# A change to a kernel

A Trainium2 kernel in raw Bass. Each change is traced through the code before it is run; then its result is given, and at the end why.

## The inputs

From the reference program:

~~~python
kernel_name = 'mk_dlrm_tower_d1_rec_r8_28fd13'
~~~

The reference program's inputs, by name, type and shape:

~~~text
r_dense_output: float32 [2048, 128]
ids: int32 [2048, 26]
tbl_0: float32 [12500, 128]
tbl_1: float32 [1250, 128]
tbl_2: float32 [1000, 128]
tbl_3: float32 [125000, 128]
tbl_4: float32 [1250, 128]
tbl_5: float32 [12500, 128]
tbl_6: float32 [12500, 128]
tbl_7: float32 [12500, 128]
tbl_8: float32 [12500, 128]
tbl_9: float32 [1250, 128]
tbl_10: float32 [12500, 128]
tbl_11: float32 [1250, 128]
tbl_12: float32 [12500, 128]
tbl_13: float32 [1250, 128]
tbl_14: float32 [12500, 128]
tbl_15: float32 [1250, 128]
tbl_16: float32 [1000, 128]
tbl_17: float32 [1000, 128]
tbl_18: float32 [1000, 128]
tbl_19: float32 [1250, 128]
tbl_20: float32 [1250, 128]
tbl_21: float32 [1250, 128]
tbl_22: float32 [1250, 128]
tbl_23: float32 [1250, 128]
tbl_24: float32 [1000, 128]
tbl_25: float32 [1000, 128]
W_top1: float32 [607, 512]
b_top1: float32 [512]
W_top2: float32 [512, 256]
b_top2: float32 [256]
W_top3: float32 [256, 1]
~~~

## The kernel

This version passes the check below. Lines that stand in the diff are not repeated here, as marked.

~~~python
from contextlib import ExitStack
import concourse.bass as bass
# ... lines 3 to 28 stand in the diff
GRAM_COLS = JH * NEIGHBOURS
GRAM_ROWS = (JH - 1) * SLOT_PITCH + NEIGHBOURS
HALF_ROWS = JH * SLOT_PITCH
GRAMS_PER_BANK = 8
GBANKS = GROUPS // GRAMS_PER_BANK
H1, H2 = 512, 256
M1, M2 = H1 // 128, H2 // 128
TBANKS = 3
COLUMN_GROUPS = [(g - 2, g) for g in range(NEIGHBOURS, 2, -3)] + [(1, 2)]
RTILES = 3
GROUP_ROWS = [last + (last in (23, 17)) for _, last in COLUMN_GROUPS]
# ... lines 40 to 48 stand in the diff
            return ctx.enter_context(nc.sbuf_tensor(name, shape, dt))
        def sem(name):
            return ctx.enter_context(nc.semaphore(name))
        index = sbuf("index", [128, 2 * PAIRS, NGATHER], i32)
        rows = [sbuf(f"rows{u}", [128, NGATHER, D], f32) for u in range(2)]
# ... lines 54 to 64 stand in the diff
        w1d = sbuf("w1d", [128, H1], f32)
        w2s = sbuf("w2s", [128, M1, H2], f32)
        w3s = sbuf("w3s", [128, M2], f32)
        b1s = sbuf("b1s", [128, M1], f32)
        b2s = sbuf("b2s", [128, M2], f32)
        hidden1 = sbuf("hidden1", [128, M1, PAIR], f32)
        hidden2 = sbuf("hidden2", [128, M2, PAIR], f32)
        y_row = sbuf("y_row", [1, PAIR], f32)
        ones = sbuf("ones", [128, 1], f32)
# ... lines 74 to 80 stand in the diff
        row_number = ctx.enter_context(nc.psum_tensor("row_number", [128, 512], f32))
        first_products = row_number[:, 256:256 + PAIR]
        products = hidden2[:, 0, :]
        h1_bank = [x_bank, g_bank]
# ... lines 85 to 95 stand in the diff
            begin = sum(n for n in KT_OF if n < kt)
            return row_number[0:KROWS, begin:begin + kt]
        index_loaded = [sem("index_loaded_first"), sem("index_loaded_rest")]
        gathered = [[sem(f"gathered{u}_{g}") for g in range(NGRP)] for u in range(2)]
        ids_loaded = [sem(f"ids_loaded{i}") for i in range(len(ID_PARTS))]
# ... lines 101 to 108 stand in the diff
        cleared = sem("cleared")
        w1d_ready = sem("w1d_ready")
# ... lines 111 to 116 stand in the diff
        dense_placed = sem("dense_placed")
        transposed = sem("transposed")
        transpose_copied = sem("transpose_copied")
        gram_done = sem("gram_done")
        gram_copied = [sem("gram_copied_dve"), sem("gram_copied_act")]
        z_shifted = sem("z_shifted")
        z_half_shifted = [sem(f"z_half_shifted{u}") for u in range(2)]
        z_half_shifted_by_pool = sem("z_half_shifted_by_pool")
        h1_summed = sem("h1_summed")
        h1_ready = sem("h1_ready")
        h2_summed = sem("h2_summed")
        h2_ready = sem("h2_ready")
        first_products_made = sem("first_products_made")
        products_made = sem("products_made")
        y_summed = sem("y_summed")
        y_copied = sem("y_copied")
        y_stored = sem("y_stored")
# ... lines 134 to 141 stand in the diff
                "p (t j g) -> p j g t", t=GRAMS_PER_BANK, j=JH)
            col = GRAMS_PER_BANK * i
            return (bank[SLOT_PITCH * j:SLOT_PITCH * j + NEIGHBOURS, j % JH, :, :],
                    blocks[0:NEIGHBOURS, :, u, j, col:col + GRAMS_PER_BANK])
        first_row = [sum(GROUP_ROWS[:c]) for c in range(SHIFTS)]
        def packed_rows(c, begin, end):
            lo, hi = COLUMN_GROUPS[c]
            return (z[first_row[c]:first_row[c] + GROUP_ROWS[c], 0:hi - lo + 1, begin:end, :, :],
                    blocks[0:GROUP_ROWS[c], lo - 1:hi, begin:end, :, :])
        @block.sync
        def _(sp):
            def load_ids(pair, part):
                begin, end = (PAIR * k for k in ID_PARTS[part])
                sp.dma_start(ids[:, begin:end], ids_onehot[bass.ds(pair, 1), begin:end].broadcast_to([128, end - begin])
                             ).then_inc(ids_loaded[part], 16)
            def load_all_ids(pair):
                for part in range(len(ids_loaded)):
                    load_ids(pair, part)
            def value(x):
                return x if isinstance(x, int) else sp.snap(x)
            sp.dma_start(index[:, 0:1, :], ids_gather[:, 0:1, :]).then_inc(index_loaded[0], 16)
            load_ids(0, 0)
            sp.dma_start(row_idx[0:KROWS, :], row_index).then_inc(row_idx_loaded, 16)
            load_ids(0, 1)
# ... lines 166 to 187 stand in the diff
            sp.dma_start(w3s[:, :], w3).then_inc(tail_weights_loaded, 16)
            sp.dma_start(b1s[:, :], b1).then_inc(tail_weights_loaded, 16)
            sp.dma_start(b2s[:, :], b2).then_inc(tail_weights_loaded, 16)
            def store_y(begin, made):
                sp.wait_ge(y_copied, made)
                sp.dma_start(y_out[bass.ds(begin, PAIR), :].rearrange("(a n) o -> a (n o)", a=1),
                             y_row[:, :]).then_inc(y_stored, 16)
# ... lines 195 to 201 stand in the diff
                sp.wait_ge(gram_copied[1], copied)
# ... lines 203 to 219 stand in the diff
            sp.wait_ge(gram_copied[0], 2 * GBANKS * PAIRS)
            sp.wait_ge(gram_copied[1], 2 * GBANKS * PAIRS)
            for c in range(SHIFTS - POOL_SHIFTS):
                place, source = packed_rows(c, 1, 2)
                sp.dma_start(place, source).then_inc(z_half_shifted[1], 16)
            store_y((last - 1) * PAIR, last)
            store_y(last * PAIR, PAIRS + 1)
            sp.wait_ge(y_stored, 16 * (PAIRS + 1))
        @block.gpsimd
        def _(pool):
            for tile in range(2 * PAIRS):
# ... lines 231 to 239 stand in the diff
                            in_offset=bass.IndirectOffsetOnAxis(ap=index[:, tile, n:n + 1], axis=0)
                        ).then_inc(gathered[u][g], 16)
            pool.wait_ge(gram_copied[0], 2 * GBANKS * PAIRS)
            pool.wait_ge(gram_copied[1], 2 * GBANKS * PAIRS)
            for c in range(SHIFTS - POOL_SHIFTS, SHIFTS):
                place, source = packed_rows(c, 1, 2)
                pool.dma_start(place, source).then_inc(z_half_shifted_by_pool, 16)
        @block.vector
        def _(dve):
            dve.memset(features[:, :, :, FEATURES:SLOT_PITCH], 0.0).then_inc(cleared, 1)
            dve.memset(z[:, :, :, :, :], 0.0).then_inc(cleared, 1)
            dve.memset(ones[:, :], 1.0).then_inc(cleared, 1)
            dve.wait_ge(row_idx_loaded, 16)
            dve.tensor_copy(row_number[0:KROWS, 0:sum(KT_OF)], row_idx[0:KROWS, :]).then_inc(row_number_ready, 1)
# ... lines 254 to 268 stand in the diff
                    numbers(KTS[k]).unsqueeze(2).broadcast_to([KROWS, KTS[k], PAIR]),
                    ALU.is_equal).then_inc(onehot_made, 1)
            def copy_blocks(s, u, first):
                if u == 0 and not first:
                    dve.wait_ge(z_shifted, 16 * SHIFTS * s)
                for i in range(GBANKS):
                    dve.wait_ge(gram_done, 2 * GBANKS * s + GBANKS * u + i + 1)
                    for j in range(J // 2):
                        source, place = bank_blocks(u, i, j)
                        last_copy = dve.tensor_copy(place, source)
                    last_copy.then_inc(gram_copied[0], 1)
            def multiply_outputs(n):
                dve.wait_ge(h2_ready, M2 * n + 1)
                dve.tensor_scalar(first_products, hidden2[:, 0, :], w3s[:, 0:1], None,
                                  ALU.mult).then_inc(first_products_made, 1)
                dve.wait_ge(h2_ready, M2 * (n + 1))
                dve.wait_ge(first_products_made, n + 1)
# ... lines 286 to 301 stand in the diff
                    dve.tensor_tensor(w1d[:, :], w1ab[:, 0, :], w1ab[:, 1, :], ALU.add).then_inc(w1d_ready, 1)
            for k in range(ONEHOT_SLOTS):
                make_onehot(0, k, True)
# ... lines 305 to 330 stand in the diff
                                   ACT.Copy).then_inc(transpose_copied, 1)
            def copy_blocks(s, u, first):
                if u == 0 and not first:
                    act.wait_ge(z_shifted, 16 * SHIFTS * s)
                for i in range(GBANKS):
                    act.wait_ge(gram_done, 2 * GBANKS * s + GBANKS * u + i + 1)
                    for j in range(J // 2, J):
                        source, place = bank_blocks(u, i, j)
                        last_copy = act.activation(place, source, ACT.Copy)
                    last_copy.then_inc(gram_copied[1], 1)
            def relu1(s, quarters, n=PAIR, bank=x_bank[::-1]):
                for m in quarters:
                    act.wait_ge(h1_summed, M1 * s + m + 1)
                    act.activation(hidden1[:, m, 0:n], bank[m % 2][:, 0:n], ACT.Relu,
                                   bias=b1s[:, m:m + 1]).then_inc(h1_ready, 1)
            def relu2(s, halves=range(M2), n=PAIR, bank=x_bank[::-1]):
                for m in halves:
                    act.wait_ge(h2_summed, M2 * s + m + 1)
                    if m == 0 and not (isinstance(s, int) and s == 0):
                        act.wait_ge(y_summed, s)
                    act.activation(hidden2[:, m, 0:n], bank[m][:, 0:n], ACT.Relu,
                                   bias=b2s[:, m:m + 1]).then_inc(h2_ready, 1)
            def y_tiles(begin, end):
                return y_row[:, :].rearrange("a (j u t) -> a u j t", j=J, u=2)[:, begin:end, :, :]
            def unit_cols(cols):
                return cols.rearrange("a (u j t) -> a u j t", j=J, t=GROUPS)
            def copy_y(s):
                act.wait_ge(y_summed, s + 1)
# ... lines 359 to 377 stand in the diff
                copy_blocks(s, 0, first)
                if not first:
                    relu1(s - 1, range(1, M1))
# ... lines 381 to 391 stand in the diff
                if not last:
                    fill_features(s + 1)
                if first:
# ... lines 395 to 407 stand in the diff
                act.wait_ge(y_summed, PAIRS + u)
                act.wait_ge(y_stored, 16 * PAIRS)
                act.activation(y_tiles(u, u + 1), unit_cols(y_bank[u]), ACT.Copy).then_inc(y_copied, 1)
            relu1(PAIRS - 1, range(M1), TILE, h1_bank[0])
            relu2(PAIRS - 1, range(M2), TILE, h2_bank)
            relu1(PAIRS, range(M1), TILE, h1_bank[1])
            copy_y_tile(0)
            relu2(PAIRS, range(M2), TILE, h2_bank)
            copy_y_tile(1)
# ... lines 417 to 454 stand in the diff
                    if not (first and n < 2):
                        pe.wait_ge(gram_copied[0], 2 * GBANKS * s + n - 1)
                        pe.wait_ge(gram_copied[1], 2 * GBANKS * s + n - 1)
                    for t in range(GRAMS_PER_BANK):
                        for h in range(HALVES):
                            p = J * (GRAMS_PER_BANK * i + t) + JH * h
                            last_mm = pe.matmul(
                                g_bank[i % 2][HALF_ROWS * h:HALF_ROWS * h + GRAM_ROWS,
                                              GRAM_COLS * t:GRAM_COLS * (t + 1)],
                                features[:, u, p:p + JH, :].rearrange("d j f -> d (j f)")[:, 0:GRAM_ROWS],
                                features[:, u, p:p + JH, 1:FEATURES], start=True, stop=True)
                    last_mm.then_inc(gram_done, 1)
            def h1_sum(m, u):
                return x_bank[(m + 1) % 2][:, 0:PAIR] if u is None else h1_bank[u][m % 2][:, 0:TILE]
# ... lines 469 to 479 stand in the diff
                if m == 0:
                    if u is None:
                        pe.wait_ge(z_shifted, 16 * SHIFTS * (n + 1))
                    else:
                        pe.wait_ge(z_half_shifted[u], 16 * (SHIFTS - u * POOL_SHIFTS))
                    if u == 1:
                        pe.wait_ge(z_half_shifted_by_pool, 16 * POOL_SHIFTS)
                for r in range(RTILES):
                    last_mm = pe.matmul(h1_sum(m, u), w1z[0:ZROWS, r, 128 * m:128 * (m + 1)],
                                        z[0:ZROWS, r, begin:end, :, :], start=False, stop=r == RTILES - 1)
                last_mm.then_inc(h1_summed, 1)
            def layer1(n, quarters, u=None):
                for m in quarters:
                    if m >= 2:
                        layer1_dense(n, m, u)
                    layer1_interactions(n, m, u)
            def layer2(n, m, width=PAIR, bank=x_bank[::-1]):
                for k in range(M1):
                    if m == 0:
                        pe.wait_ge(h1_ready, M1 * n + max(k + 1, M1 - 1))
                    last_mm = pe.matmul(bank[m][:, 0:width], w2s[:, k, 128 * m:128 * (m + 1)],
                                        hidden1[:, k, 0:width], start=k == 0, stop=k == M1 - 1)
                last_mm.then_inc(h2_summed, 1)
            def layer3(n):
                pe.wait_ge(products_made, n + 1)
                pe.matmul(x_bank[1][0:1, 0:PAIR], ones[:, :], products[:, :], start=True, stop=True
                          ).then_inc(y_summed, 1)
            def layer3_of_tile(n, out):
                for k in range(M2):
                    pe.wait_ge(h2_ready, M2 * n + k + 1)
                    last_mm = pe.matmul(out, w3s[:, k:k + 1], hidden2[:, k, 0:TILE], start=k == 0, stop=k == M2 - 1)
# ... lines 511 to 517 stand in the diff
                if not first:
                    layer1_dense(s - 1, 1)
                    layer1(s - 1, range(1, M1))
# ... lines 521 to 531 stand in the diff
                if last:
# ... lines 533 to 539 stand in the diff
                    pe.wait_ge(tail_weights_loaded, 64)
            pe.wait_ge(cleared, 3)
            fill_features(0, True)
            over_pairs(pe, step)
            for u in range(2):
                if u == 1:
                    pe.wait_ge(gram_copied[0], 2 * GBANKS * PAIRS)
                    pe.wait_ge(gram_copied[1], 2 * GBANKS * PAIRS)
                layer1_dense(PAIRS - 1 + u, 0, u)
                if u == 0:
                    pe.wait_ge(y_copied, PAIRS - 1)
                layer1_dense(PAIRS - 1 + u, 1, u)
                layer1(PAIRS - 1 + u, range(M1), u)
                if u == 1:
                    layer3_of_tile(PAIRS - 1, y_bank[0])
                for m in range(M2):
                    layer2(PAIRS - 1 + u, m, TILE, h2_bank)
            layer3_of_tile(PAIRS, y_bank[1])
def pair_weight_rows():
    feature = (0,) + tuple(f + 1 for f in GATHER_FIELDS) + tuple(f + 1 for f in ONEHOT_FIELDS)
    at = []
    for (lo, hi), group_rows in zip(COLUMN_GROUPS, GROUP_ROWS):
        for left in range(group_rows):
            line = []
            for right in range(lo, lo + RTILES):
                if left < right <= hi:
                    a, b = sorted((feature[left], feature[right]))
                    line.append(D + a * (2 * FEATURES - a - 1) // 2 + b - a - 1)
                else:
                    line.append(-1)
            at.append(line)
    return at
def kernel(**inputs):
# ... lines 573 to 579 stand in the diff
    w_pairs[at >= 0] = w1[at[at >= 0]]
# ... lines 581 to 588 stand in the diff
                                     for kt in KT_OF], axis=1),
        "w_pairs": w_pairs,
        "w_dense": np.stack([w1[:D], w1[-D:]]),
        "b1": np.asarray(inputs["b_top1"]).reshape(M1, 128).T,
        "w2": np.asarray(inputs["W_top2"]),
        "b2": np.asarray(inputs["b_top2"]).reshape(M2, 128).T,
# ... lines 595 to 600 stand in the diff
    ap = {name: nc.dram_tensor(name, a.shape, mybir.dt.from_np(a.dtype), kind="ExternalInput").ap()
          for name, a in arrays.items()}
    y = nc.dram_tensor("y", (BATCH, 1), mybir.dt.float32, kind="ExternalOutput").ap()
    build(nc, ap["ids_gather"], ap["ids_onehot"], ap["dense_t"], [ap[f"tbl_{f}"] for f in range(FIELDS)],
          ap["identity"], ap["row_index"], ap["w_pairs"], ap["w_dense"], ap["b1"], ap["w2"],
          ap["b2"], ap["w3"], y)
    return run_bass_kernel_spmd(nc, [arrays], core_ids=[0]).results[0]["y"]
~~~

## The check

Each version is built for the chip and then run in the instruction-level simulator with its race detector on. The run must end, and the outputs must be finite and agree with the reference within bounds. A version can fail by a data race, a semaphore race, a deadlock, NaN or inf, wrong values, a read of memory that it has not written, or a refusal by the build. The simulator fills memory that was never written with NaN and refuses most reads of bytes that still belong to an earlier tile.

## Change 1, to the kernel above

~~~diff
--- before.py
+++ after.py
@@ -3,26 +3,31 @@
 from concourse import mybir
 BATCH, FIELDS, D = 2048, 26, 128
 ONEHOT_FIELDS = (1, 2, 16, 4, 17, 18, 9, 24, 25)
-TABLE_ROWS = (1250, 1000, 1000) * 3
-GATHER_FIELDS = tuple(f for f in range(FIELDS) if f not in ONEHOT_FIELDS)
+EXTRA_FIELD = 11
+TABLE_FIELDS = ONEHOT_FIELDS + (EXTRA_FIELD,)
+TABLE_ROWS = (1250, 1000, 1000) * 3 + (1250,)
+GATHER_FIELDS = tuple(f for f in range(FIELDS) if f not in TABLE_FIELDS) + (EXTRA_FIELD,)
 K1H, NGATHER = len(ONEHOT_FIELDS), len(GATHER_FIELDS)
+NTABLES = len(TABLE_FIELDS)
 FEATURES = FIELDS + 1
 SLOT_PITCH = 32
 TILE, PAIR = 128, 256
 PAIRS = BATCH // PAIR
+FIRST_EXTRA = PAIRS - 2
 J = 4
 GROUPS = TILE // J
 GROUP_AT = (0, 4, 8, 12, 16, 17)
 GRP = 4
 NGRP = len(GROUP_AT) - 1
-KROWS = 125
-EVEN_ROWS = KROWS // 16 * 16
-KTS = tuple(n // KROWS for n in TABLE_ROWS)
+KROWS = 128
+KTS = tuple(-(-n // KROWS) for n in TABLE_ROWS)
 KT_OF = sorted(set(KTS))
 KT_MAX = max(KTS)
 ONEHOT_SLOTS = 3
-ID_PARTS = ((0, 1), (1, 3), (3, 6), (6, 9))
+ID_PARTS = ((0, 1), (1, 3), (3, 6), (6, 10))
 RAW_SLOTS = 5
+SPLIT_BY_PE = (4, 6, 8)
+EARLY = 2
 NEIGHBOURS = FEATURES - 1
 HALVES = 2
 JH = J // HALVES
@@ -40,9 +45,19 @@
 ZROWS = sum(GROUP_ROWS)
 SHIFTS = len(COLUMN_GROUPS)
 POOL_SHIFTS = 4
+def is_extra(s):
+    return isinstance(s, int) and s >= FIRST_EXTRA
+def lookups(s):
+    return K1H + is_extra(s)
+def lookups_before(s):
+    return (K1H + 1) * s - FIRST_EXTRA if is_extra(s) else K1H * s
+def groups(s):
+    return NGRP - is_extra(s)
+def groups_before(s, u):
+    return (NGRP - 1) * (2 * s + u) + 2 * FIRST_EXTRA if is_extra(s) else NGRP * (2 * s + u)
 def build(nc, ids_gather, ids_onehot, dense_t, tables, identity, row_index,
           w_pairs, w_dense, b1, w2, b2, w3, y_out):
-    f32, f32r, i32 = mybir.dt.float32, mybir.dt.float32r, mybir.dt.int32
+    f32, f32r, i32, i16 = mybir.dt.float32, mybir.dt.float32r, mybir.dt.int32, mybir.dt.int16
     ALU, ACT = mybir.AluOpType, mybir.ActivationFunctionType
     with ExitStack() as ctx:
         def sbuf(name, shape, dt):
@@ -54,11 +69,12 @@
         features = sbuf("features", [128, 2, TILE, SLOT_PITCH], f32)
         blocks = sbuf("blocks", [128, NEIGHBOURS, 2, J, GROUPS], f32)
         z = sbuf("z", [128, RTILES, 2, J, GROUPS], f32)
-        dense = sbuf("dense", [128, BATCH], f32)
-        table_hi = [sbuf(f"table_hi{k}", [128, KTS[k], D], f32r) for k in range(K1H)]
-        table_lo = [sbuf(f"table_lo{k}", [128, KTS[k], D], f32r) for k in range(K1H)]
+        dense_feature = sbuf("dense_feature", [128, PAIR], f32)
+        dense = sbuf("dense", [128, PAIR], f32)
+        table_hi = [sbuf(f"table_hi{k}", [128, KTS[k], D], f32r) for k in range(NTABLES)]
+        table_lo = [sbuf(f"table_lo{k}", [128, KTS[k], D], f32r) for k in range(NTABLES)]
         onehot = [sbuf(f"onehot{i}", [128, KTS[i], PAIR], f32r) for i in range(ONEHOT_SLOTS)]
-        ids = sbuf("ids", [128, K1H * PAIR], i32)
+        ids = sbuf("ids", [128, NTABLES * PAIR], i16)
         row_idx = sbuf("row_idx", [128, sum(KT_OF)], i32)
         ident = sbuf("ident", [128, 128], f32)
         w1z = sbuf("w1z", [128, RTILES, H1], f32)
@@ -74,7 +90,8 @@
         w1ab = hidden1[:, :, :].rearrange("p m c -> p (m c)").rearrange("p (a n) -> p a n", a=2)
         raw_places = blocks[:, :, :, :, :].rearrange("p g u j t -> p (g u j t)")[:, 0:RAW_SLOTS * KT_MAX * D].rearrange(
             "p (i t d) -> p i t d", i=RAW_SLOTS, t=KT_MAX)
-        table_raw = [raw_places[0:KROWS, k % RAW_SLOTS, 0:KTS[k], :] for k in range(K1H)]
+        table_raw = [raw_places[0:KROWS, k % RAW_SLOTS, 0:KTS[k], :] for k in range(NTABLES)]
+        minus_ident = table_lo[K1H - 1][:, KTS[K1H - 1] - 1, :]
         t_bank = [ctx.enter_context(nc.psum_tensor(f"t_bank{i}", [128, GRP, TILE], f32)) for i in range(TBANKS)]
         g_bank = [ctx.enter_context(nc.psum_tensor(f"g_bank{i}", [128, 512], f32)) for i in range(2)]
         x_bank = [ctx.enter_context(nc.psum_tensor(f"x_bank{i}", [128, 512], f32)) for i in range(2)]
@@ -85,11 +102,20 @@
         h2_bank = [t_bank[m][:, 0, :] for m in range(M2)]
         y_bank = [t_bank[2][0:1, 0, :], x_bank[0][0:1, 0:TILE]]
         STAGED_KT = 512 // D
-        part_at = [(k, begin) for k in range(K1H) for begin in range(0, KTS[k], STAGED_KT)]
+        part_at = [(k, begin) for k in range(NTABLES) for begin in range(0, KTS[k], STAGED_KT)]
         def parts_of(k):
             return [(n, begin, min(begin + STAGED_KT, KTS[k])) for n, (of, begin) in enumerate(part_at) if of == k]
-        def parts_split(k):
-            return parts_of(k)[-1][0] + 1
+        def by_pe(n):
+            return part_at[n][0] in SPLIT_BY_PE
+        def parts_by_pe(n):
+            return sum(by_pe(i) for i in range(n))
+        def wait_part_done(eng, n):
+            if by_pe(n):
+                eng.wait_ge(rest_copied, parts_by_pe(n + 1))
+            else:
+                eng.wait_ge(table_split, n + 1 - parts_by_pe(n + 1))
+        def wait_split(eng, k):
+            wait_part_done(eng, parts_of(k)[-1][0])
         def staged_hi(n, kt):
             return g_bank[n % 2][0:KROWS, 0:kt * D].rearrange("p (t d) -> p t d", d=D)
         def numbers(kt):
@@ -101,8 +127,9 @@
         row_idx_loaded = sem("row_idx_loaded")
         row_number_ready = sem("row_number_ready")
         ident_loaded = sem("ident_loaded")
+        dense_feature_loaded = sem("dense_feature_loaded")
         dense_loaded = sem("dense_loaded")
-        table_loaded = [sem(f"table_loaded{k}") for k in range(K1H)]
+        table_loaded = [sem(f"table_loaded{k}") for k in range(NTABLES)]
         w1z_loaded = sem("w1z_loaded")
         w1ab_loaded = sem("w1ab_loaded")
         tail_weights_loaded = sem("tail_weights_loaded")
@@ -111,6 +138,9 @@
         table_hi_ready = sem("table_hi_ready")
         hi_staged = sem("hi_staged")
         table_split = sem("table_split")
+        minus_ident_ready = sem("minus_ident_ready")
+        rest_summed = sem("rest_summed")
+        rest_copied = sem("rest_copied")
         onehot_made = sem("onehot_made")
         lookup_done = sem("lookup_done")
         lookup_copied = sem("lookup_copied")
@@ -134,8 +164,10 @@
         block = ctx.enter_context(nc.Block())
         def over_pairs(eng, step):
             step(0, True, False)
-            with eng.Fori(1, PAIRS - 1) as s:
+            with eng.Fori(1, FIRST_EXTRA - 1) as s:
                 step(s, False, False)
+            for pair in range(FIRST_EXTRA - 1, PAIRS - 1):
+                step(pair, False, False)
             step(PAIRS - 1, False, True)
         def bank_blocks(u, i, j):
             bank = g_bank[i % 2][:, 0:GRAMS_PER_BANK * GRAM_COLS].rearrange(
@@ -166,22 +198,34 @@
             sp.sem_inc(y_stored, 16)
             def load_table(k):
                 if k >= RAW_SLOTS:
-                    sp.wait_ge(table_split, parts_split(k - RAW_SLOTS))
-                table = tables[ONEHOT_FIELDS[k]].rearrange("(p t) d -> p t d", t=KTS[k])
-                for begin, end in ((0, EVEN_ROWS), (EVEN_ROWS, KROWS)):
-                    sp.dma_start(table_raw[k][begin:end, :, :], table[begin:end, :, :]).then_inc(table_loaded[k], 16)
+                    wait_split(sp, k - RAW_SLOTS)
+                sp.dma_start(table_raw[k], tables[TABLE_FIELDS[k]].rearrange("(p t) d -> p t d", t=KTS[k])
+                             ).then_inc(table_loaded[k], 16)
+            def load_dense_feature(pair):
+                sp.dma_start(dense_feature[:, :], dense_t[:, bass.ds(pair * PAIR, PAIR)]
+                             ).then_inc(dense_feature_loaded, 16)
+            def load_dense(pair):
+                sp.dma_start(dense[:, :], dense_t[:, bass.ds(pair * PAIR, PAIR)]).then_inc(dense_loaded, 16)
             for k in range(RAW_SLOTS):
                 load_table(k)
+                if k == 0:
+                    sp.dma_start(ident[:, :], identity).then_inc(ident_loaded, 16)
                 if k == 1:
                     sp.dma_start(index[:, 1:, :], ids_gather[:, 1:, :]).then_inc(index_loaded[1], 16)
                 if k in (2, 4):
                     load_ids(0, k // 2 + 1)
-            sp.dma_start(ident[:, :], identity).then_inc(ident_loaded, 16)
-            for k in range(RAW_SLOTS, K1H):
+            load_dense_feature(0)
+            for k in range(RAW_SLOTS, NTABLES):
                 load_table(k)
-            sp.dma_start(dense[:, :], dense_t).then_inc(dense_loaded, 16)
-            sp.wait_ge(onehot_made, K1H)
-            load_all_ids(1)
+                if k == K1H - 1:
+                    for part in range(2):
+                        sp.wait_ge(onehot_made, ID_PARTS[part][1])
+                        load_ids(1, part)
+            for part in range(2, len(ids_loaded)):
+                sp.wait_ge(onehot_made, min(ID_PARTS[part][1], K1H))
+                load_ids(1, part)
+            sp.wait_ge(dense_placed, 1)
+            load_dense_feature(1)
             sp.dma_start(w1z[0:ZROWS, :, :], w_pairs).then_inc(w1z_loaded, 16)
             sp.dma_start(w1ab, w_dense.rearrange("a p n -> p a n")).then_inc(w1ab_loaded, 16)
             sp.dma_start(w2s[:, :, :], w2.rearrange("(k p) n -> p k n", p=128)).then_inc(tail_weights_loaded, 16)
@@ -195,7 +239,8 @@
             def step(s, first, load_more):
                 copied = value(2 * GBANKS * (s + 1))
                 y_begin, y_made = value((s - 1) * PAIR), value(s)
-                onehots, next_ids = value(K1H * (s + 2)), value(s + 2)
+                layers, pair = value(M1 * s), value(s)
+                onehots, next_pair = value(lookups_before(s + 2)), value(s + 2)
                 if not first:
                     store_y(y_begin, y_made)
                 sp.wait_ge(gram_copied[0], copied)
@@ -203,17 +248,24 @@
                 for c in range(SHIFTS):
                     place, source = packed_rows(c, 0, 2)
                     sp.dma_start(place, source).then_inc(z_shifted, 16)
+                if not first:
+                    sp.wait_ge(h1_summed, layers)
+                load_dense(pair)
                 if load_more:
+                    sp.wait_ge(dense_placed, next_pair)
+                    load_dense_feature(next_pair)
                     sp.wait_ge(onehot_made, onehots)
-                    load_all_ids(next_ids)
+                    load_all_ids(next_pair)
             step(0, True, True)
-            with sp.Fori(1, PAIRS - 2) as s:
+            with sp.Fori(1, FIRST_EXTRA - 1) as s:
                 step(s, False, True)
-            step(PAIRS - 2, False, False)
+            for pair in range(FIRST_EXTRA - 1, PAIRS - 1):
+                step(pair, False, pair < PAIRS - 2)
             last = PAIRS - 1
             sp.wait_ge(gram_copied[0], 2 * GBANKS * last + GBANKS)
             sp.wait_ge(gram_copied[1], 2 * GBANKS * last + GBANKS)
             sp.wait_ge(h1_summed, M1 * last)
+            load_dense(last)
             for c in range(SHIFTS):
                 place, source = packed_rows(c, 0, 1)
                 sp.dma_start(place, source).then_inc(z_half_shifted[0], 16)
@@ -231,9 +283,9 @@
                 u = tile % 2
                 if tile < 2:
                     pool.wait_ge(index_loaded[tile], 16)
-                for g in range(NGRP):
+                for g in range(groups(tile // 2)):
                     if tile >= 2:
-                        pool.wait_ge(transposed, NGRP * (tile - 2) + g + 1)
+                        pool.wait_ge(transposed, groups_before(tile // 2 - 1, u) + g + 1)
                     for n in range(GROUP_AT[g], GROUP_AT[g + 1]):
                         pool.indirect_dma_start(
                             out=rows[u][:, n, :], out_offset=None, in_=tables[GATHER_FIELDS[n]],
@@ -254,15 +306,19 @@
             dve.wait_ge(row_number_ready, 1)
             def split_table(k):
                 for n, begin, end in parts_of(k):
-                    dve.wait_ge(hi_staged, n + 1)
+                    dve.wait_ge(hi_staged, n + 1 - parts_by_pe(n))
                     dve.tensor_tensor(table_lo[k][0:KROWS, begin:end, :], table_raw[k][:, begin:end, :],
                                       staged_hi(n, end - begin), ALU.subtract).then_inc(table_split, 1)
             def make_onehot(s, k, first):
                 for part, (begin, _) in enumerate(ID_PARTS):
                     if k == begin:
                         dve.wait_ge(ids_loaded[part], 16 * (s + 1))
-                if not (first and k < ONEHOT_SLOTS):
-                    dve.wait_ge(lookup_done, K1H * s + k - ONEHOT_SLOTS + 1)
+                if k == 0 and is_extra(s - 1):
+                    dve.wait_ge(lookup_done, lookups_before(s))
+                elif k < ONEHOT_SLOTS and is_extra(s - 1):
+                    dve.wait_ge(lookup_done, lookups_before(s) + k - ONEHOT_SLOTS)
+                elif not (first and k < ONEHOT_SLOTS):
+                    dve.wait_ge(lookup_done, lookups_before(s) + k - ONEHOT_SLOTS + 1)
                 dve.tensor_tensor(
                     onehot[k % ONEHOT_SLOTS][0:KROWS, :, :],
                     ids[0:KROWS, PAIR * k:PAIR * (k + 1)].unsqueeze(1).broadcast_to([KROWS, KTS[k], PAIR]),
@@ -286,16 +342,15 @@
                 dve.scalar_tensor_tensor(products, hidden2[:, 1, :], w3s[:, 1:2],
                                          first_products, ALU.mult, ALU.add).then_inc(products_made, 1)
             def step(s, first, last):
-                between = 1 if first else ONEHOT_SLOTS
                 copy_blocks(s, 0, first)
                 if not last:
-                    for k in range(between):
+                    for k in range(EARLY if first else 0, ONEHOT_SLOTS):
                         make_onehot(s + 1, k, False)
                 if not first:
                     multiply_outputs(s - 1)
                 copy_blocks(s, 1, first)
                 if not last:
-                    for k in range(between, K1H):
+                    for k in range(ONEHOT_SLOTS, lookups(s + 1)):
                         make_onehot(s + 1, k, False)
                 if first:
                     dve.wait_ge(w1ab_loaded, 16)
@@ -305,26 +360,38 @@
             for k in range(K1H):
                 if k >= ONEHOT_SLOTS:
                     make_onehot(0, k, True)
-                split_table(k)
+                if k not in SPLIT_BY_PE:
+                    split_table(k)
+            for k in range(EARLY):
+                make_onehot(1, k, False)
+                if k == 0:
+                    split_table(K1H)
             over_pairs(dve, step)
         @block.scalar
         def _(act):
             def round_table(k):
-                act.wait_ge(table_loaded[k], 32)
+                act.wait_ge(table_loaded[k], 16)
                 act.activation(table_hi[k][0:KROWS, :, :], table_raw[k], ACT.Copy).then_inc(table_hi_ready, 1)
+                if k in SPLIT_BY_PE:
+                    return
                 act.wait_ge(table_hi_ready, k + 1)
                 for n, begin, end in parts_of(k):
                     if n >= 2:
-                        act.wait_ge(table_split, n - 1)
+                        wait_part_done(act, n - 2)
                     act.activation(staged_hi(n, end - begin), table_hi[k][0:KROWS, begin:end, :].bitcast(f32),
                                    ACT.Copy).then_inc(hi_staged, 1)
+            def copy_rests(k):
+                for n, begin, end in parts_of(k):
+                    act.wait_ge(rest_summed, parts_by_pe(n + 1))
+                    act.activation(table_lo[k][0:KROWS, begin:end, :], staged_hi(n, end - begin),
+                                   ACT.Copy).then_inc(rest_copied, 1)
             def slot(i):
                 return features[:, :, :, i].rearrange("d u (t j) -> d j u t", j=J)
             def in_order(cols):
                 return cols.rearrange("d (j u t) -> d j u t", j=J, u=2)
-            def copy_transposes(s, u, groups=range(NGRP)):
-                for g in groups:
-                    act.wait_ge(transposed, NGRP * (2 * s + u) + g + 1)
+            def copy_transposes(s, u, some):
+                for g in some:
+                    act.wait_ge(transposed, groups_before(s, u) + g + 1)
                     begin, end = GROUP_AT[g], GROUP_AT[g + 1]
                     act.activation(features[:, u, :, 1 + begin:1 + end],
                                    t_bank[g % TBANKS][:, 0:end - begin, :].rearrange("d f p -> d p f"),
@@ -359,19 +426,21 @@
                 act.wait_ge(y_stored, 16 * (s + 1))
                 act.activation(y_tiles(0, 2), unit_cols(x_bank[1][0:1, 0:PAIR]), ACT.Copy).then_inc(y_copied, 1)
             def place_dense(s):
-                act.activation(slot(0), in_order(dense[:, bass.ds(s * PAIR, PAIR)]),
+                act.wait_ge(dense_feature_loaded, 16 * (s + 1))
+                act.activation(slot(0), in_order(dense_feature[:, :]),
                                ACT.Copy).then_inc(dense_placed, 1)
             def copy_lookup(s, k):
-                act.wait_ge(lookup_done, K1H * s + k + 1)
-                act.activation(slot(1 + NGATHER + k), in_order(x_bank[k % 2][:, 0:PAIR]),
+                act.wait_ge(lookup_done, lookups_before(s) + k + 1)
+                act.activation(slot(1 + NGATHER + k if k < K1H else NGATHER), in_order(x_bank[k % 2][:, 0:PAIR]),
                                ACT.Copy).then_inc(lookup_copied, 1)
             def fill_features(s):
-                for k in range(K1H):
+                for k in range(lookups(s)):
                     copy_lookup(s, k)
                     if k == 0:
                         place_dense(s)
-                    if k >= K1H - NGRP:
-                        copy_transposes(s, 0, range(k - (K1H - NGRP), k - (K1H - NGRP) + 1))
+                    g = k - lookups(s) + groups(s)
+                    if g >= 0:
+                        copy_transposes(s, 0, range(g, g + 1))
             def step(s, first, last):
                 if not first:
                     relu1(s - 1, range(1))
@@ -381,11 +450,11 @@
                 copy_transposes(s, 1, range(2))
                 if not first:
                     relu2(s - 1, range(1))
-                late = NGRP - 1 if last else NGRP
+                late = groups(s) - last
                 copy_transposes(s, 1, range(2, late))
                 if not first:
                     relu2(s - 1, range(1, M2))
-                copy_transposes(s, 1, range(late, NGRP))
+                copy_transposes(s, 1, range(late, groups(s)))
                 copy_blocks(s, 1, first)
                 if not first:
                     copy_y(s - 1)
@@ -395,13 +464,16 @@
                     act.wait_ge(tail_weights_loaded, 64)
             for k in range(ONEHOT_SLOTS):
                 round_table(k)
+            act.wait_ge(ident_loaded, 16)
+            act.activation(minus_ident, ident[:, :], ACT.Copy, scale=-1.0).then_inc(minus_ident_ready, 1)
             for k in range(K1H):
                 copy_lookup(0, k)
-                if k + ONEHOT_SLOTS < K1H:
+                if k + 2 in SPLIT_BY_PE:
+                    copy_rests(k + 2)
+                if k + ONEHOT_SLOTS < NTABLES:
                     round_table(k + ONEHOT_SLOTS)
                 if k >= K1H - NGRP:
                     copy_transposes(0, 0, range(k - (K1H - NGRP), k - (K1H - NGRP) + 1))
-            act.wait_ge(dense_loaded, 16)
             place_dense(0)
             over_pairs(act, step)
             def copy_y_tile(u):
@@ -417,38 +489,50 @@
         @block.tensor
         def _(pe):
             def look_up(s, k, first):
-                pe.wait_ge(onehot_made, K1H * s + k + 1)
+                pe.wait_ge(onehot_made, lookups_before(s) + k + 1)
                 if first:
-                    pe.wait_ge(table_split, parts_split(k))
+                    wait_split(pe, k)
                 if k >= 2:
-                    pe.wait_ge(lookup_copied, K1H * s + k - 1)
+                    pe.wait_ge(lookup_copied, lookups_before(s) + k - 1)
                 for kt in range(KTS[k]):
                     for part, table in enumerate((table_hi[k], table_lo[k])):
                         last_mm = pe.matmul(x_bank[k % 2][:, 0:PAIR], table[0:KROWS, kt, :],
                                             onehot[k % ONEHOT_SLOTS][0:KROWS, kt, :],
                                             start=kt + part == 0, stop=kt + part == KTS[k])
                 last_mm.then_inc(lookup_done, 1)
-            def transpose_rows(s, u, groups=range(NGRP)):
-                for g in groups:
+            def transpose_rows(s, u, some):
+                for g in some:
                     begin, end = GROUP_AT[g], GROUP_AT[g + 1]
                     pe.wait_ge(gathered[u][g], 16 * (end - begin) * (s + 1))
                     if g >= TBANKS:
-                        pe.wait_ge(transpose_copied, 2 * NGRP * s + NGRP * u + g - TBANKS + 1)
+                        pe.wait_ge(transpose_copied, groups_before(s, u) + g - TBANKS + 1)
                     for i in range(end - begin):
                         last_mm = pe.transpose(t_bank[g % TBANKS][:, i, :], rows[u][:, begin + i, :], ident[:, :])
                     last_mm.then_inc(transposed, 1)
-            def fill_features(s, first):
-                for k in range(K1H):
+            def split_table(k):
+                pe.wait_ge(table_hi_ready, k + 1)
+                for n, begin, end in parts_of(k):
+                    wait_part_done(pe, n - 2)
+                    pe.matmul(staged_hi(n, end - begin), ident[:, :], table_raw[k][:, begin:end, :],
+                              start=True, stop=False)
+                    pe.matmul(staged_hi(n, end - begin), minus_ident, table_hi[k][:, begin:end, :],
+                              start=False, stop=True).then_inc(rest_summed, 1)
+            def fill_features(s, first, begin=0):
+                for k in range(begin, lookups(s)):
                     if k == 1 and not (isinstance(s, int) and s < 2):
                         pe.wait_ge(y_copied, s - 1)
+                    if first and k + 1 in SPLIT_BY_PE:
+                        if k + 1 == SPLIT_BY_PE[0]:
+                            pe.wait_ge(ident_loaded, 16)
+                            pe.wait_ge(minus_ident_ready, 1)
+                        split_table(k + 1)
                     look_up(s, k, first)
-                    if k >= K1H - NGRP:
-                        if first and k == K1H - NGRP:
-                            pe.wait_ge(ident_loaded, 16)
-                        transpose_rows(s, 0, range(k - (K1H - NGRP), k - (K1H - NGRP) + 1))
+                    g = k - lookups(s) + groups(s)
+                    if g >= 0:
+                        transpose_rows(s, 0, range(g, g + 1))
             def multiply_features(s, u, first):
-                pe.wait_ge(transpose_copied, NGRP * (2 * s + u + 1))
-                pe.wait_ge(lookup_copied, K1H * (s + 1))
+                pe.wait_ge(transpose_copied, groups_before(s, u) + groups(s))
+                pe.wait_ge(lookup_copied, lookups_before(s) + lookups(s))
                 pe.wait_ge(dense_placed, s + 1)
                 for i in range(GBANKS):
                     n = GBANKS * u + i
@@ -469,11 +553,10 @@
             def layer1_dense(n, m, u=None):
                 if m >= 2:
                     pe.wait_ge(h1_ready, M1 * n + m - 1)
-                if u is None:
-                    pair, begin, end = dense[:, bass.ds(n * PAIR, PAIR)], 0, 2
-                else:
-                    pair, begin, end = dense[:, BATCH - PAIR:BATCH], u, u + 1
-                x = pair.rearrange("d (j u t) -> d u j t", j=J, u=2)[:, begin:end, :, :]
+                begin, end = (0, 2) if u is None else (u, u + 1)
+                if m == 0 and not u:
+                    pe.wait_ge(dense_loaded, 16 * (n + 1))
+                x = dense[:, :].rearrange("d (j u t) -> d u j t", j=J, u=2)[:, begin:end, :, :]
                 pe.matmul(h1_sum(m, u), w1d[:, 128 * m:128 * (m + 1)], x, start=True, stop=False)
             def layer1_interactions(n, m, u=None):
                 begin, end = (0, 2) if u is None else (u, u + 1)
@@ -511,7 +594,7 @@
                 last_mm.then_inc(y_summed, 1)
             def step(s, first, last):
                 if not first:
-                    pe.wait_ge(lookup_copied, K1H * (s + 1) - 1)
+                    pe.wait_ge(lookup_copied, lookups_before(s) + lookups(s) - lookups(s) % 2)
                     layer1_dense(s - 1, 0)
                     layer1(s - 1, range(1))
                 multiply_features(s, 0, first)
@@ -521,11 +604,14 @@
                 transpose_rows(s, 1, range(2))
                 if not first:
                     layer2(s - 1, 0)
-                late = NGRP - 1 if last else NGRP
+                late = groups(s) - last if not first else TBANKS
                 transpose_rows(s, 1, range(2, late))
                 if not first:
                     layer2(s - 1, 1)
-                transpose_rows(s, 1, range(late, NGRP))
+                else:
+                    for k in range(EARLY):
+                        look_up(1, k, False)
+                transpose_rows(s, 1, range(late, groups(s)))
                 multiply_features(s, 1, first)
                 if not first:
                     layer3(s - 1)
@@ -533,7 +619,7 @@
                     return
                 if not first:
                     pe.wait_ge(h2_ready, M2 * s)
-                fill_features(s + 1, False)
+                fill_features(s + 1, False, EARLY if first else 0)
                 if first:
                     pe.wait_ge(w1z_loaded, 16)
                     pe.wait_ge(w1d_ready, 1)
@@ -573,7 +659,7 @@
     import numpy as np
     import concourse.bacc as bacc
     from concourse.bass_utils import run_bass_kernel_spmd
-    ids = np.asarray(inputs["ids"])
+    ids = np.ascontiguousarray(np.asarray(inputs["ids"]))
     w1 = np.asarray(inputs["W_top1"])
     at = np.array(pair_weight_rows())
     w_pairs = np.zeros((ZROWS, RTILES, H1), w1.dtype)
@@ -581,8 +667,8 @@
     by_tile = ids.reshape(PAIRS, J, 2, GROUPS, FIELDS).transpose(0, 2, 3, 1, 4)
     arrays = {
         "ids_gather": by_tile[..., list(GATHER_FIELDS)].reshape(2 * PAIRS, TILE, NGATHER).transpose(1, 0, 2),
-        "ids_onehot": ids[:, list(ONEHOT_FIELDS)].reshape(PAIRS, PAIR, K1H).transpose(0, 2, 1).reshape(
-            PAIRS, K1H * PAIR),
+        "ids_onehot": ids.view(np.int16)[:, 0::2][:, list(TABLE_FIELDS)].reshape(PAIRS, PAIR, NTABLES).transpose(
+            0, 2, 1).reshape(PAIRS, NTABLES * PAIR),
         "dense_t": np.asarray(inputs["r_dense_output"]).T,
         "identity": np.eye(128, dtype=np.float32),
         "row_index": np.concatenate([np.arange(KROWS * kt, dtype=np.int32).reshape(KROWS, kt)
@@ -595,6 +681,10 @@
         "w3": np.asarray(inputs["W_top3"]).reshape(M2, 128).T,
     }
     arrays |= {f"tbl_{f}": np.asarray(inputs[f"tbl_{f}"]) for f in range(FIELDS)}
+    for k, f in enumerate(TABLE_FIELDS):
+        rows = np.zeros((KROWS * KTS[k], D), np.float32)
+        rows[:TABLE_ROWS[k]] = arrays[f"tbl_{f}"]
+        arrays[f"tbl_{f}"] = rows
     arrays = {name: np.ascontiguousarray(a) for name, a in arrays.items()}
     nc = bacc.Bacc("TRN2", target_bir_lowering=False, num_devices=1,
                    dynamic_dma_scratch_size=4096)
~~~

### Trace

**Step 1. The diff in order.**
- Constants: field 11 becomes a tenth table (`EXTRA_FIELD`). `KROWS` is 128, `KTS` becomes a ceiling, `FIRST_EXTRA` = 6, `SPLIT_BY_PE` = (4, 6, 8), `EARLY` = 2.
- New counters: `lookups`, `lookups_before`, `groups`, `groups_before`.
- SBUF: `dense` shrinks to one pair, `dense_feature` is new, `ids` becomes i16, there are ten table pairs, and `minus_ident` lies inside `table_lo[8]`.
- Split waits: `wait_part_done` and `wait_split` over `table_split` and `rest_copied`.
- SP: table, ids and dense loads are reordered.
- Pool: group counts change.
- DVE: skips the splits of 4, 6, 8. It adds two early onehots and `split_table(K1H)`.
- ACT: adds `copy_rests`, the write of `minus_ident`, and the extra lookup copy.
- PE: adds its own `split_table`, early look-ups of pair 1, and new dense waits.
- Host: ids low halves and padded tables.

**Step 2. Shapes and host data.** 1250/128 rounds up to 10 and 1000/128 to 8. `rows` is zero-filled, so all 128 partitions are defined. `ids.view(np.int16)[:, 0::2]` takes the low halves of int32 ids. The ids reach the i32 `index` by an SP DMA, which the Trainium skill (DMA) says cannot cast, so they are int32. GATHER has 16 + 1 = 17 fields with field 11 last, alone in group (16,17). `slot(NGATHER)` = slot 17 is its place, and `pair_weight_rows` puts it there too. These agree.

**Step 3. Counters across the switch.** `lookups_before(6)` = 60-6 = 54 = 9*6. For 7 it is 64 and for 8 it is 74. `groups_before(6,0)` = 48+12 = 60 = 5*12, and for (7,0) it is 68. `over_pairs` runs the register loop over s = 1..4, which touches s+1 = 5 at most, then Python 5, 6, 7. SP's register loop asks for s+2 up to 6, where 9*6 = 54 still holds. Pool uses `groups_before(tile//2 - 1, u) + g + 1`: tile 12 waits 50+g+1 for pair 5, right.

**Step 4. Onehot slots.** Pair 6, k=9 uses slot 0 with 10 blocks. Pair 7, k=0 also uses slot 0 and waits 64, all of pair 6. k=1 waits 64+1-3 = 62, i.e. lookup k=7 of pair 6, slot 1's last user. k=2 waits 63, which is k=8. The early onehot(1,0) waits lookup_done 7 (k=6, slot 0) and onehot(1,1) waits 8. Ids parts 0 and 1 of pair 1 are loaded after onehot_made 1 and 3. All sound.

**Step 5. Parts numbering.** Tables give 3,2,2,3,2,2,3,2,2,3 parts: k=4 has 10-11, k=6 has 14-16, k=8 has 19-20, k=9 has 21, 22, 23. Staging is `g_bank[n % 2]`: 21 in bank 1, 22 in bank 0, 23 in bank 1. Seven parts belong to PE.

**Step 6. Can the mixed splitting deadlock?** PE at k=3 splits table 4. It needs table_hi_ready 5 (ACT loop k=1) and parts 8, 9 (DVE, staged at ACT k=0). ACT at k=2 waits in `copy_rests(4)` for PE k=3, whose earlier work needs nothing later from ACT. Table 6 at PE k=5 needs parts 12-13, staged at ACT k=2. Its part 16 waits the copy of 14, made at ACT k=4. Table 8 at PE k=7 needs table_hi_ready 9 (ACT k=5) and parts 17-18, staged at ACT k=4. SP's `load_table(9)` waits table 4 only. No cycle appears.

**Step 7. `minus_ident`.** It occupies block 7 of `table_lo[8]`. ACT writes it before the loop, and PE waits minus_ident_ready. `copy_rests(8)` overwrites it for part 20 only after rest_summed 7, when PE's last use has completed. Closed by `act.wait_ge(rest_summed, parts_by_pe(n + 1))`. The operands pair f32 with f32 and f32r with f32r.

**Step 8. Who waits for the split of table 9?** Before the change, every table was looked up in pair 0, so `look_up` waited for the last split before any Gram product. Now pair 0 has `lookups(0)` = 9. PE waits `wait_split(pe, k)` only up to k=8, which is rest_copied 7. DVE runs `split_table(K1H)` after onehot(1,0), reading `staged_hi` for 21, 22, 23 and raising table_split to 15, 16, 17.
ACT runs `round_table(9)` at k=6. Staging 23 waits `wait_part_done(act, 21)`, which is table_split 15. Nothing there asks for 16 or 17. SP's last split wait is for table 4.

**Step 9. What reuses those banks?** PE's first step calls `multiply_features(0, 0, True)` directly. Its waits are transpose_copied 5, lookup_copied 9 and dense_placed 1. All are raised by ACT, which is known only to have seen table_split 15. Then `if not (first and n < 2)` skips the gram_copied waits for n=0 and n=1, so PE writes g_bank[0] and g_bank[1]. Could another chain cover DVE's reads of 22 and 23? onehot_made 9 comes before split 9 in DVE order, and the gathers of tiles 0 and 1 wait only on `index_loaded`. The early look-up that waits onehot_made 10-11 stands after this multiply. No chain is found: DVE's reads of bank 0 (part 22) and bank 1 (part 23) are unordered with PE's writes. The Trainium skill (PSUM) calls a TensorE write beside a VectorE read of one bank and quadrant a collision.

**Step 10. The same hole in SBUF.** Raw slot 4 is elements 5120..6399 of `blocks`. ACT's `copy_blocks(0, 0, True)` waits only gram_done 1 and writes j = 2, 3 for all neighbours on partitions 0..25, including neighbours 20..24 inside that range. DVE reads `table_raw[9]` there for parts 22 and 23. ACT's block copies are not ordered after these reads. This is a second unordered pair.

**Step 11. Does timing hide it?** After staging 23, ACT still makes two lookup copies, two transpose copies and the dense placement, so DVE usually finishes first and values would come out right. That is a habit of the schedule, not a semaphore.

**Step 12. Remaining places.** `dense` is reloaded after h1_summed 4*s, so pair s-1 has been read, and PE waits dense_loaded 16*(n+1). `dense_feature` is reloaded after dense_placed. Early look-ups (1,0) and (1,1) use x_bank after lookup_copied 9. Transposes with late = 3 keep their bank waits. All are ordered.

**Step 13. Weighing.** The values look right and no cycle shows. The fault found is the unawaited split of table 9 against the first Gram writes and ACT's block copies. A detector that goes by ordering should report a data race. If it goes only by overlap in simulated time, the kernel could pass.

Verdict before the run: it fails with a data race (chance of passing: 20 in 100).

### Result

The version failed with a data race.

~~~text
PsumBankConflict: PSUM bank conflict (core 0): PE WRITE(g_bank0) and the earlier DVE READ(g_bank0) both use PSUM bank 3, partitions 0-31, and nothing orders them: the earlier instruction is DVE instruction #30 and engine PE is only synchronized with DVE instructions through #29.
Prior Instruction I-1184 : DVE TensorTensor wait:S[hi_staged]>=16 out=[dt.float32r@table_lo9_set+512:[[1280, 128], [1, 512]]] in=[dt.float32@blocks_set+5632:[[6656, 128], [1, 512]], dt.float32@g_bank0_set:[[512, 128], [1, 512]]] op=AluOpType.subtract  update:S[table_split]++1
Current Instruction I-2315 :  PE Matmult wait:S[dense_placed]>=1 out=[dt.float32@g_bank0_set:[[512, 58], [1, 52]]] in=[dt.float32@features_set+1:[[8192, 128], [32, 2], [1, 26]], dt.float32@features_set:[[8192, 128], [1, 58]]] start_tensor_calc=True stop_tensor_calc=True tile_size=(128, 64) tile_position=(0, 0) 
~~~

## Trying a fix

Step 9 found this. DVE instruction #30, waiting hi_staged 16, is the table 9 split of part 22; I-2315 is PE's first Gram write of g_bank0. PE needs table_split 17, parts 22 and 23 included, which through gram_done also orders ACT's block copies of step 10.

~~~diff
--- before.py
+++ after.py
@@ -627,4 +627,5 @@
             pe.wait_ge(cleared, 3)
             fill_features(0, True)
+            wait_split(pe, K1H)
             over_pairs(pe, step)
             for u in range(2):
~~~

`wait_split(pe, K1H)` asks for table_split 24 - 7 = 17, the last count, before either Gram bank is written. DVE reaches it with lookup_done 7 and ids parts already free to load, and ACT stages part 23 without any Gram product, so no cycle should arise. ACT's first block copy waits for gram_done and inherits the order. The remaining risk is a separate fault later in the run, in the early look-ups or the extra pairs, which this stop concealed. Chance of passing: 87 in 100.

The patched version passed the check.

The run confirms that waiting for all of table 9's split removes the reported conflict, and it shows no further fault or deadlock; the patched version was not run on a chip. The patch cures the fault. It gives up only the overlap of the first Gram products with DVE's last splits, and keeps the whole change. The same wait could stand in `multiply_features`, ahead of its first product for `first` and `u == 0`.

## Why change 1 failed

Before the change, every table was looked up in pair 0, so each look-up awaited its own table's split before any Gram product. That protected both staging banks, and it made the test `if not (first and n < 2)` safe although it skips the `gram_copied` waits.

The rule comes from the message: same bank and partitions, and nothing orders the two. The Trainium skill (PSUM) says such an overlap raises `PSUM_COLLISION` and mostly gives the reader wrong data. A run on the chip can therefore go wrong whenever the two overlap; this was not run there.

The trace in hindsight. Step 9 decided it: it named part 22 in bank 0, the `table_split` 15 that ACT had seen, and the skipped waits.

Step 11 is false in "two transpose copies". Within the k=6 pass `round_table(9)` precedes the copy of group 2, and groups 3 and 4 follow at k=7 and k=8, so there are three. The argument stands.

The result settles Step 13's doubt: the detector goes by ordering. Step 9's bank 1 pair (part 23) and Step 10's pair (ACT's block copies over raw slot 4) are not in the message. The patched version has neither, since PE waits for all 17 DVE splits before the product whose `gram_done` releases ACT.

When a prologue item has no consumer in the first pair, as table 9 had none in pair 0, check that the next writers of its staging bank and raw buffer are still ordered after its last read, directly or through another engine, above all where a `first` test skips waits.
